# A change to a kernel

A Trainium2 kernel in Tile for eight cores. Each change is traced through the code before it is run; then its result is given, and at the end why.

## The inputs

From the reference program:

~~~python
kernel_name = 'mk_xattn_ffn_d2_seqx_r4_aa91db'
~~~

The reference program's inputs, by name, type and shape, before any split over the cores:

~~~text
x: bfloat16 [4, 512, 256]
ctx_1024: bfloat16 [4, 1024, 256]
L0_xattn_cos: bfloat16 [1024, 32]
L0_xattn_sin: bfloat16 [1024, 32]
L0_xattn_ln_lat_g: bfloat16 [256]
L0_xattn_ln_lat_b: bfloat16 [256]
L0_xattn_ln_ctx_g: bfloat16 [256]
L0_xattn_ln_ctx_b: bfloat16 [256]
L0_xattn_Wq: bfloat16 [256, 1024]
L0_xattn_Wkv: bfloat16 [256, 2048]
L0_xattn_Wo: bfloat16 [1024, 256]
L0_xattn_bo: bfloat16 [256]
L0_ffn_router_w: bfloat16 [8, 256]
L0_ffn_router_b: bfloat16 [8]
L0_ffn_expert_w: bfloat16 [8, 256, 256]
L0_ffn_expert_b: bfloat16 [8, 256]
L1_xattn_Wq: bfloat16 [256, 16, 64]
L1_xattn_bq: bfloat16 [16, 64]
L1_xattn_Wk: bfloat16 [256, 16, 64]
L1_xattn_bk: bfloat16 [16, 64]
L1_xattn_Wv: bfloat16 [256, 16, 64]
L1_xattn_bv: bfloat16 [16, 64]
L1_xattn_Wo: bfloat16 [16, 64, 256]
L1_xattn_bo: bfloat16 [256]
L1_ffn_Wq: bfloat16 [256, 512]
L1_ffn_Wk: bfloat16 [256, 512]
L1_ffn_Ws: bfloat16 [256, 40]
L1_ffn_Wd: bfloat16 [256, 40]
L1_ffn_Wv: bfloat16 [5, 256, 64]
L1_ffn_Wo: bfloat16 [5, 64, 256]
~~~

## The kernel

This version passes the check below. Parts that the changes do not touch are left out, as marked.

~~~python
import concourse.bass as bass
import concourse.tile as tile
from concourse import mybir
from concourse import replica_groups as RG
from concourse.masks import make_identity
BF = mybir.dt.bfloat16
F32 = mybir.dt.float32
U32 = mybir.dt.uint32
AF = mybir.ActivationFunctionType
ALU = mybir.AluOpType
AX = mybir.AxisListType
POOL = mybir.EngineType.Pool
EPS = 1e-5
# ... lines 14 to 33 left out
def kernel(tc, ins, outs):
    nc = tc.nc
    ins = {k: v[:] for k, v in ins.items()}
    PE, ACT, DVE, PL, SP = nc.tensor, nc.scalar, nc.vector, nc.gpsimd, nc.sync
    import contextlib
    from collections import deque
    I32 = mybir.dt.int32
    with contextlib.ExitStack() as es:
        W = es.enter_context(tc.sbuf_pool(name="w", bufs=1))
        R = es.enter_context(tc.sbuf_pool(name="r", bufs=3))
        ps = es.enter_context(tc.psum_pool(name="ps", bufs=2))
        es.enter_context(tc.manual_schedule())
        def wt(name, shape, dt=BF, tag=None):
            return W.tile(shape, dt, name=name, tag=tag or name, bufs=1)
        def pm(name, tag):
            return ps.tile([128, 512], F32, name=name, tag=tag, bufs=1)
        def pmb(name, tag):
            return ps.tile([128, 1024], BF, name=name, tag=tag, bufs=1)
        ctx = wt("ctx", [128, 4, 256])
        SP.dma_start(out=ctx[:], in_=ins["ctx_1024"][0].rearrange("(n p) d -> p n d", p=128))
        xin = wt("xin", [128, 2, 256])
        wkv0 = wt("wkv0", [128, 2, 2048], tag="A")
# ... lines 56 to 58 left out
        vrow, flat, r0 = {}, {}, 0
        for nm in ("L0_xattn_ln_ctx_g", "L0_xattn_ln_ctx_b", "L0_xattn_ln_lat_g", "L0_xattn_ln_lat_b", "L1_xattn_bq", "L1_xattn_bk", "L1_xattn_bv"):
            src = ins[nm]
# ... lines 62 to 75 left out
        SP.dma_start(out=cs[:, :, 2, :], in_=ins["L0_xattn_cos"].rearrange("(n p) d -> p n d", p=128))
        SP.dma_start(out=cs[:, :, 1, :], in_=ins["L0_xattn_sin"].rearrange("(n p) d -> p n d", p=128))
# ... lines 78 to 82 left out
        SP.dma_start(out=wkv0[:, :, 1024:1536], in_=kvsrc[:, :, 1024:1536])
        SP.dma_start(out=wkv0[:, :, 512:1024], in_=kvsrc[:, :, 512:1024])
        SP.dma_start(out=wq0[:, :, 512:1024], in_=q0src[:, :, 512:1024])
        SP.dma_start(out=wkv0[:, :, 1536:2048], in_=kvsrc[:, :, 1536:2048])
# ... lines 87 to 91 left out
        wv1 = load_w("wv1", ins["L1_xattn_Wv"].rearrange("d h k -> d (h k)"), 1024)
        ew = wt("ew", [128, 8, 2, 256], tag="B")
        SP.dma_start(out=ew[:], in_=ins["L0_ffn_expert_w"].rearrange("e (b p) d -> p e b d", p=128))
        wo0 = wt("wo0", [128, 8, 256])
        SP.dma_start(out=wo0[:], in_=ins["L0_xattn_Wo"].rearrange("(k p) f -> p k f", p=128))
        bo0 = wt("bo0", [1, 256])
        SP.dma_start(out=bo0[:], in_=ins["L0_xattn_bo"].unsqueeze(0))
        for nm in ("L1_xattn_bk", "L1_xattn_bq", "L1_xattn_bv"):
            vload(SP, nm)
        rw = wt("rw", [8, 256])
# ... lines 102 to 109 stand in the diff
        wkf = load_w("wkf", ins["L1_ffn_Wk"], 512)
        wsd = wt("wsd", [128, 2, 80])
        SP.dma_start(out=wsd[:, :, 0:40], in_=ins["L1_ffn_Ws"].rearrange("(k p) f -> p k f", p=128))
        SP.dma_start(out=wsd[:, :, 40:80], in_=ins["L1_ffn_Wd"].rearrange("(k p) f -> p k f", p=128))
# ... lines 114 to 118 left out
        SP.dma_start(out=wof[:, 0:2, :], in_=woflat[0:256, :].rearrange("(n p) f -> p n f", p=128))
        SP.dma_start(out=wof[0:64, 2, :], in_=woflat[256:320, :])
        late = {}
        def late_weights():
            late["wq1"] = a = wt("wq1", [128, 2, 1024], tag="wq")
            SP.dma_start(out=a[:], in_=ins["L1_xattn_Wq"].rearrange("(k p) h f -> p k (h f)", p=128))
            late["wo1"] = b = wt("wo1", [128, 8, 256], tag="wks")
# ... lines 126 to 136 stand in the diff
        PL.iota(iota8[:], pattern=[[1, 8]], base=0, channel_multiplier=0, allow_small_or_imprecise_dtypes=True)
# ... lines 138 to 144 stand in the diff
        k0r = [wt(f"k0r{g}", [128, 2, 512]) for g in range(4)]
        v0o = [wt(f"v0o{g}", [128, 4, 8, 65]) for g in range(2)]
        v0r = [wt(f"v0r{g}", [128, 4, 8, 65]) for g in range(2)]
        k1o = [wt(f"k1o{g}", [128, 2, 512]) for g in range(4)]
        k1r = [wt(f"k1r{g}", [128, 2, 512]) for g in range(4)]
        v1o = [wt(f"v1o{g}", [128, 4, 8, 65]) for g in range(2)]
        v1r = [wt(f"v1r{g}", [128, 4, 8, 65]) for g in range(2)]
        kfo = [wt(f"kfo{g}", [128, 4, 128]) for g in range(2)]
        kfr = [wt(f"kfr{g}", [128, 4, 128]) for g in range(2)]
        vfo = [wt(f"vfo{g}", [128, 8, 65]) for g in range(2)]
        vfr = [wt(f"vfr{g}", [128, 8, 65]) for g in range(2)]
# ... lines 156 to 163 left out
        def send(dst, src):
            s = cc.sems[sem_no[0]]
            sem_no[0] += 1
            for arm in tc.SwitchCoreId([POOL], n=128):
                cc.remote_dma(dst[:], src[:], remote_sem=s, **_route(arm, (arm.logical % 8) ^ 1))
            pending.append((dst, s))
        def recv(dst):
# ... lines 171 to 201 stand in the diff
                PE.transpose(p[:, k * 128:(k + 1) * 128], xn[:, k * 128:(k + 1) * 128], ident[:])
            return p
        def evac2(p):
            t = R.tile([128, 2, 128], BF, name="xnT", tag="xnT")
            DVE.tensor_copy(t[:], p[:, 0:256].rearrange("p (k t) -> p k t", k=2))
# ... lines 207 to 222 stand in the diff
        def swap_halves(hf, e0, e1):
            cols = slice(hf * 512, (hf + 1) * 512)
            for q, eng in ((0, e0), (1, e1)):
                for k in range(2):
# ... lines 227 to 229 left out
        swap_halves(0, ACT.copy, ACT.copy)
        PL.tensor_scalar(out=cs[:, :, 0, :], in0=cs[:, :, 1, :], scalar1=-1.0, scalar2=None, op0=ALU.mult)
        crep = wt("crep", [128, 4, 2, 4, 32])
        PL.tensor_copy(crep[:, :, 0], cs[:, :, 2, :].unsqueeze(2).to_broadcast([128, 4, 4, 32]))
# ... lines 234 to 240 stand in the diff
        DVE.tensor_scalar(out=ctxnT[:, 0, :], in0=pc[:, 0:512], scalar1=vcol("L0_xattn_ln_ctx_g", 0), scalar2=vcol("L0_xattn_ln_ctx_b", 0), op0=ALU.mult, op1=ALU.add)
        ACT.activation(out=ctxnT[:, 1, :], in_=pc[:, 512:1024], func=AF.Identity, scale=vcol("L0_xattn_ln_ctx_g", 1), bias=vcol("L0_xattn_ln_ctx_b", 1))
        ropeT = wt("ropeT", [128, 2, 512])
        pr = ps.tile([128, 2, 1024], BF, name="pr", tag="sc", bufs=2)
        for j in range(2):
            for i in range(4):
# ... lines 247 to 254 stand in the diff
            yield 1.05
            t1 = R.tile([128, 512], BF, name="t1", bufs=2)
# ... lines 257 to 263 stand in the diff
            for _ in g:
# ... lines 265 to 275 stand in the diff
            ln = R.tile([128, 256], BF, name="ln", tag="xn")
            DVE.tensor_scalar(out=ln[:], in0=xin[:, i, :], scalar1=xmv[:, i, 0:1], scalar2=rr[:, i:i + 1], op0=ALU.subtract, op1=ALU.mult)
            for k in range(2):
                PE.transpose(pl_[:, k, i * 128:(i + 1) * 128], ln[:, k * 128:(k + 1) * 128], ident[:])
        for k in range(2):
# ... lines 281 to 292 stand in the diff
                    PE.matmul(p[:, j * 256:(j + 1) * 256], wq0[:, k, pr_ * 128:(pr_ + 1) * 128], latT[:, k, :], start=(k == 0), stop=(k == 1))
            yield 0.53
            ACT.copy(q0[g][:], p[:].rearrange("p (j t) -> p j t", j=2))
        def v_task(dst, rem, lhs, w, off, hh, engs, bank):
            for i in range(4):
                p = pm("pv_", bank())
                for k in range(2):
                    PE.matmul(p[:], lhs[:, k, i * 128:(i + 1) * 128], w[:, k, off + hh * 512:off + (hh + 1) * 512], start=(k == 0), stop=(k == 1))
# ... lines 301 to 307 stand in the diff
                self.gen, self.lane, self.done, self.name = gen, lane, False, name
                tasks[name] = self
                lanes[lane].append(self)
        def step(lane):
            q = lanes[lane]
            while q:
                try:
                    return next(q[0].gen)
                except StopIteration:
                    q[0].done = True
                    q.popleft()
            return None
        def ensure(names):
            for nm in names:
                t = tasks[nm]
                n = 0
                while not t.done:
                    step(t.lane)
                    n += 1
                    assert n < 200, nm
        class Slot:
            def __init__(self, scores, cols, clip, pv, post, needs, needs_pv, rv=()):
                self.scores, self.cols, self.clip, self.pv, self.post = scores, cols, clip, pv, post
                self.needs, self.needs_pv, self.rv = needs, needs_pv, rv
                self.s = self.P = None
        def emit_scores(sl):
            ensure(sl.needs)
            sl.s = ps.tile([128, 2, 512], F32, name="s", tag="sc", bufs=2)
            sl.scores(sl.s)
        def emit_exp(sl):
            sl.P = R.tile([128, 2, 512], BF, name="P", tag="P", bufs=4)
            n = sl.cols
            ACT.activation(out=sl.P[:, :, 0:n], in_=sl.s[:, :, 0:n], func=AF.Exp, scale=0.125)
        def emit_clip(sl):
            if sl.clip:
                DVE.tensor_scalar(out=sl.P[:], in0=sl.P[:], scalar1=CLIP_LO, scalar2=CLIP_HI, op0=ALU.max, op1=ALU.min)
# ... lines 344 to 374 stand in the diff
            banks = {}
            left = {}
            out = []
            for pair, t, g in order:
                left[(pair // 2, t)] = left.get((pair // 2, t), 0) + 1
            for pair, t, g in order:
                def scores(s, pair=pair, t=t, g=g):
                    kt = (kr if g else ko)[pair // 2]
                    if g:
                        recv(kt)
                    for i in range(4):
                        for h in range(2):
                            rows = slice(64 * h, 64 * h + 64)
                            PE.matmul(s[:, h, i * 128:(i + 1) * 128], kt[rows, pair % 2, i * 128:(i + 1) * 128], q(pair, t)[rows], start=True, stop=True)
                def pv(P, pair=pair, t=t, g=g):
# ... lines 390 to 396 stand in the diff
                        recv(vt)
                    left[key] -= 1
                    for i in range(4):
                        for h in range(2):
                            PE.matmul(o[:, 2 * (pair % 2) + h, :], P[:, h, i * 128:(i + 1) * 128], vt[:, i, (pair % 4) * 2 + h, :], start=first and i == 0 and h == 0, stop=(g == 1 and i == 3), skip_group_check=True)
                def post(pair=pair, t=t):
                    key = (pair // 2, t)
                    if left[key] or (L, t, pair // 2) in normed:
                        return
                    normed.add((L, t, pair // 2))
                    o = banks[key]
                    rc = R.tile([128, 4], F32, name="rc")
                    DVE.reciprocal(out=rc[:], in_=o[:, :, 64])
                    DVE.tensor_tensor(out=on[L][t][:, 4 * (pair // 2):4 * (pair // 2) + 4, :], in0=o[:, :, 0:64], in1=rc[:].unsqueeze(2).to_broadcast([128, 4, 64]), op=ALU.mult)
                out.append(Slot(scores, 512, L == 0, pv, post, kneed(pair, t), vneed(pair)))
            return out
        ewT = wt("ewT", [128, 2, 8, 256])
# ... lines 414 to 420 stand in the diff
                            c = (k * 2 + j) * 256 + b * 128
# ... lines 422 to 428 stand in the diff
            DVE.tensor_copy(rwT[:], p[:, 0:16].rearrange("p (k e) -> p k e", k=2))
        def oproj(L, t, wo, bias, resid, tagT, tagO, res):
            oT = R.tile([128, 8, 128], BF, name="oT", tag="oT", bufs=2)
            po = None
            for g in range(4):
                while (L, t, g) not in normed:
                    yield 0.0
                p = pmb("oTp", tagT)
                for j in range(2):
                    pr_ = 2 * g + j
                    PE.transpose(p[:, j * 128:(j + 1) * 128], on[L][t][:, 2 * pr_:2 * pr_ + 2, :].rearrange("p h f -> p (h f)"), ident[:])
                yield 0.14
                DVE.tensor_copy(oT[:, 2 * g:2 * g + 2, :], p[:, 0:256].rearrange("p (k t) -> p k t", k=2))
                if tagO != tagT or g == 3:
                    if po is None:
                        po = pm("po", tagO)
                        PE.matmul(po[:, 0:256], ones[:], bias()[:], start=True, stop=False)
                    for k in (range(2 * g, 2 * g + 2) if tagO != tagT else range(8)):
                        PE.matmul(po[:, 0:256], oT[:, k, :], wo()[:, k, :], start=False, stop=(k == 7))
                    yield 0.3 if tagO != tagT else 1.2
            xo = R.tile([128, 256], F32, name="xo", tag="xres", bufs=4)
            DVE.tensor_tensor(out=xo[:], in0=po[:, 0:256], in1=resid(), op=ALU.add)
            res.append(xo)
        x1, x2, x3 = [[], []], [[], []], [[], []]
# ... lines 453 to 517 stand in the diff
            DVE.tensor_scalar(out=k1o[pr_ // 2][:, pr_ % 2, :], in0=p[:], scalar1=vcol("L1_xattn_bk", pr_), scalar2=None, op0=ALU.add)
            if pr_ % 2 == 1:
# ... lines 520 to 548 stand in the diff
            DVE.tensor_tensor(out=bo1v[:], in0=p[0:1, 0:256], in1=bo1[:], op=ALU.add)
        qf = {}
        mo = [wt(f"mo{t}", [128, 8, 5]) for t in range(2)]
        def top2(l, out, name):
# ... lines 553 to 558 left out
            DVE.tensor_tensor(out=E[:], in0=E[:], in1=tri[:].unsqueeze(1).to_broadcast([128, 8, 5, 5]), op=ALU.mult)
            DVE.tensor_tensor(out=G[:], in0=G[:], in1=E[:], op=ALU.add)
            rk = R.tile([128, 8, 5], F32, name=name + "rk", tag="rk")
            DVE.reduce_sum(out=rk[:], in_=G[:], axis=AX.X)
# ... lines 563 to 581 stand in the diff
            yield 0.95
            gl = R.tile([128, 2, 8, 5], F32, name="gl")
            DVE.tensor_copy(gl[:], pg[:, 0:80].rearrange("p (a h e) -> p a h e", a=2, e=5))
            ACT.copy(kfo[t][:], pk[:].rearrange("p (j t) -> p j t", j=4))
            send(kfr[t], kfo[t])
            xv = R.tile([128, 5, 64], BF, name="xv", bufs=2)
# ... lines 588 to 594 stand in the diff
            qf[t] = wt(f"qf{t}", [128, 4, 128], tag=f"q0_{t}")
            ACT.copy(qf[t][:], pq[:].rearrange("p (j t) -> p j t", j=4))
            mv_ = R.tile([128, 8, 5], F32, name="mv_")
            top2(gl[:, 0], mv_[:], nm + "v")
            DVE.tensor_scalar(out=sg[:], in0=sg[:], scalar1=1.0, scalar2=None, op0=ALU.add)
# ... lines 600 to 611 stand in the diff
            ACT.copy(vfo[t][:, :, 0:64], pvv[:].rearrange("p (h f) -> p h f", f=64))
# ... lines 613 to 657 stand in the diff
                    PE.matmul(p[0:n, b * 128:(b + 1) * 128], tmo[t][:, h].rearrange("p e f -> p (e f)")[:, b * 128:b * 128 + n], ident[:], start=(h == 0), stop=(h == 7))
# ... lines 659 to 665 stand in the diff
            DVE.tensor_tensor(out=yout[:, t, :], in0=po[:, 0:256], in1=x3[t][0][:], op=ALU.add)
            s = cc.sems[16 + t]
            for arm in tc.SwitchCoreId([POOL], n=128):
                cc.remote_dma(gat[:, arm.logical % 8, t, :], yout[:, t, :], remote_sem=s, **_route(arm, 0))
        def out_store(t):
            total = sum(_engines(r, 0) for r in range(8))
            for arm in tc.SwitchCoreId([POOL], n=128):
                if arm.logical % 8 == 0:
                    cc.wait_inc(cc.sems[16 + t], total, acquire=[gat[:, :, t, :]])
            SP.dma_start(out=outs[0].rearrange("b (h n p) f -> p (b h) n f", h=2, n=2)[:, :, t, :], in_=gat[:, :, t, :])
        act4 = [ACT.copy] * 4
        dve4 = [DVE.tensor_copy] * 4
        mix4 = [ACT.copy, DVE.tensor_copy] * 2
        run(q0_task(0))
# ... lines 680 to 688 stand in the diff
        for nm, g in [("v0_0", v0_task(0, act4)), ("k0_2", k0_task(2)), ("q0_1", q0_task(1)), ("k0_3", k0_task(3)),
# ... lines 690 to 698 stand in the diff
        order1 = []
        for t in range(2):
            for g_ in range(4):
                order1 += [(2 * g_, t, 0), (2 * g_ + 1, t, 0), (2 * g_, t, 1), (2 * g_ + 1, t, 1)]
        slots = attn_slots(0, order0, lambda p, t: q0[p // 2][:, p % 2, t * 128:(t + 1) * 128], k0o, k0r, v0o, v0r,
# ... lines 704 to 733 stand in the diff
~~~

## The check

Each version is built for the chip and then run in the instruction-level simulator with its race detector on. The run must end, and the outputs must be finite and agree with the reference within bounds. A version can fail by a data race, a semaphore race, a deadlock, NaN or inf, wrong values, a read of memory that it has not written, or a refusal by the build. The simulator fills memory that was never written with NaN and refuses most reads of bytes that still belong to an earlier tile. Tile gives a tile its slot at its first write; tiles of one tag take their slots in the order in which the code first writes them, while other ready work may be reordered; a deadlock over slots is found when the kernel is built.

## Change 1, to the kernel above

~~~diff
--- before.py
+++ after.py
@@ -102,8 +102,8 @@
         SP.dma_start(out=rw[:], in_=ins["L0_ffn_router_w"])
         rb = wt("rb", [1, 8])
         SP.dma_start(out=rb[:], in_=ins["L0_ffn_router_b"].unsqueeze(0))
-        eb = wt("eb", [1, 2048])
-        SP.dma_start(out=eb[:], in_=ins["L0_ffn_expert_b"].rearrange("e o -> (e o)").unsqueeze(0))
+        eb = wt("eb", [8, 256])
+        SP.dma_start(out=eb[:], in_=ins["L0_ffn_expert_b"])
         bo1 = wt("bo1", [1, 256])
         SP.dma_start(out=bo1[:], in_=ins["L1_xattn_bo"].unsqueeze(0))
         wqf = load_w("wqf", ins["L1_ffn_Wq"], 512)
@@ -126,11 +126,12 @@
             SP.dma_start(out=b[:], in_=ins["L1_xattn_Wo"].rearrange("(n a) k f -> (a k) n f", a=2))
         gat = wt("gat", [128, 8, 2, 256])
         ident = wt("ident", [128, 128])
+        DVE.memset(gat[:].bitcast(F32), 0.0)
+        epsc = wt("epsc", [128, 3], F32)
+        PL.memset(epsc[:, 0:1], EPS)
+        PL.memset(epsc[:, 1:2], EPS * EPS)
+        ACT.activation(out=epsc[:, 2:3], in_=epsc[:, 0:1], func=AF.Ln)
         make_identity(nc, ident[:])
-        DVE.memset(gat[:].bitcast(F32), 0.0)
-        warm = wt("warm", [128, 1], F32)
-        DVE.memset(warm[:], 0.0)
-        ACT.activation(out=warm[:], in_=warm[:], func=AF.Exp)
         ones = wt("ones", [1, 128])
         DVE.memset(ones[:], 1.0)
         iota8 = wt("iota8", [128, 8], F32)
@@ -138,7 +139,7 @@
         tri = wt("tri", [128, 5, 5])
         PL.memset(tri[:], 1.0)
         PL.affine_select(out=tri[:], in_=tri[:], compare_op=ALU.is_gt, fill=0.0, base=0, pattern=[[1, 5], [-1, 5]], channel_multiplier=0)
-        for i in range(9):
+        for i in range(14):
             wu = ps.tile([128, 2, 512], F32, name="wu", tag="sc", bufs=2)
             PE.matmul(wu[:, 0, :], gat[:, 0, 0, 0:128], gat[:, 1].rearrange("p n f -> p (n f)"), start=True, stop=True)
         k0o = [wt(f"k0o{g}", [128, 2, 512]) for g in range(4)]
@@ -171,31 +172,25 @@
             while any(d is dst for d, _ in pending):
                 d, s = pending.popleft()
                 cc.wait_inc(s, _engines(0, 1), acquire=[d[:]])
-        def rsqrt(vh, n, name):
-            y = R.tile([128, n], I32, name=name + "y", tag=f"ny{n}")
-            DVE.tensor_scalar(out=y[:], in0=vh.bitcast(I32), scalar1=1, scalar2=None, op0=ALU.logical_shift_right)
-            DVE.tensor_scalar(out=y[:], in0=y[:], scalar1=-1.0, scalar2=float(0x5F3759DF - 0x400000 - 2 ** 31), op0=ALU.mult, op1=ALU.add)
-            yf = y[:].bitcast(F32)
-            t = R.tile([128, n], F32, name=name + "t", tag=f"nt{n}")
-            for _ in range(3):
-                DVE.tensor_tensor(out=t[:], in0=yf, in1=yf, op=ALU.mult)
-                DVE.tensor_tensor(out=t[:], in0=t[:], in1=vh, op=ALU.mult)
-                DVE.scalar_tensor_tensor(out=yf, in0=t[:], scalar=1.5, in1=yf, op0=ALU.subtract, op1=ALU.mult)
-            return yf
+        def rsqrt(var, n, name, scale=1.0, eps=0):
+            y = R.tile([128, n], F32, name=name + "y", tag=f"ny{n}")
+            ACT.activation(out=y[:], in_=var, func=AF.Ln, scale=scale, bias=epsc[:, eps:eps + 1])
+            ACT.activation(out=y[:], in_=y[:], func=AF.Exp, scale=-0.5)
+            return y
         def stats(mv, src, n):
             for i in range(n):
                 st = R.tile([128, 6], F32, name="st", tag="st", bufs=4)
                 DVE.bn_stats(out=st[:], in_=src(i))
                 DVE.bn_aggr(out=mv[:, i, :], in_=st[:])
-        def ln_rows(src, name):
+        def ln_gen(src, name, res):
             mv = R.tile([128, 1, 2], F32, name=name + "mv", tag="mv1")
             stats(mv, lambda i: src, 1)
-            vh = R.tile([128, 1], F32, name=name + "vh", tag="vh1")
-            DVE.tensor_scalar(out=vh[:], in0=mv[:, :, 1], scalar1=EPS, scalar2=0.5, op0=ALU.add, op1=ALU.mult)
-            r = rsqrt(vh[:], 1, name)
+            yield 0
+            r = rsqrt(mv[:, :, 1], 1, name)
             xn = R.tile([128, 256], BF, name=name + "xn", tag="xn")
-            DVE.tensor_scalar(out=xn[:], in0=src, scalar1=mv[:, 0, 0:1], scalar2=r, op0=ALU.subtract, op1=ALU.mult)
-            return xn
+            DVE.tensor_scalar(out=xn[:], in0=src, scalar1=mv[:, 0, 0:1], scalar2=r[:, 0:1], op0=ALU.subtract, op1=ALU.mult)
+            res.append(xn)
+            yield 0
         def transpose2(xn, tag):
             p = pmb("pT", tag)
             for k in range(2):
@@ -207,16 +202,16 @@
             return t
         cmv = wt("cmv", [128, 4, 2], F32)
         stats(cmv, lambda i: ctx[:, i, :], 4)
-        cvh = wt("cvh", [128, 4], F32)
-        DVE.tensor_scalar(out=cvh[:], in0=cmv[:, :, 1], scalar1=EPS, scalar2=0.5, op0=ALU.add, op1=ALU.mult)
-        cr = rsqrt(cvh[:], 4, "c")
+        cr = rsqrt(cmv[:, :, 1], 4, "c")
+        xmv = wt("xmv", [128, 2, 2], F32)
+        stats(xmv, lambda i: xin[:, i, :], 2)
         ctxn = wt("ctxn", [128, 4, 256], tag="cn")
         for i in range(4):
             DVE.tensor_scalar(out=ctxn[:, i, :], in0=ctx[:, i, :], scalar1=cmv[:, i, 0:1], scalar2=cr[:, i:i + 1], op0=ALU.subtract, op1=ALU.mult)
         vc = wt("vc", [128, 32], F32)
         def vcol(nm, k):
             return vc[:, vrow[nm] + k:vrow[nm] + k + 1]
-        pv = pmb("pv", "mb")
+        pv = pmb("pv", "m1")
         PE.transpose(pv[:, 0:8], vec[0:8, :], ident[0:8, 0:8])
         ACT.copy(vc[:, 0:8], pv[:, 0:8])
         wks = wt("wks", [128, 2, 1024], tag="wks")
@@ -234,7 +229,7 @@
         for a in range(2):
             PL.tensor_copy(crep[:, :, 1, 2 * a:2 * a + 2, :], cs[:, :, 0:2, :])
         ctxnT = wt("ctxnT", [128, 2, 512])
-        pc = pmb("pc", "mc")
+        pc = pmb("pc", "m0")
         for k in range(2):
             for i in range(4):
                 PE.transpose(pc[:, k * 512 + i * 128:k * 512 + (i + 1) * 128], ctxn[:, i, k * 128:(k + 1) * 128], ident[:])
@@ -247,8 +242,8 @@
                 PE.transpose(pr[:, j, i * 128:(i + 1) * 128], crep[:, i, j].rearrange("p q f -> p (q f)"), ident[:])
         ACT.copy(ropeT[:], pr[:, :, 0:512])
         def k0_task(pr_, mov=False):
-            pa = pm("pka", "mc")
-            pb = pm("pkb", "mb")
+            pa = pm("pka", "m0")
+            pb = pm("pkb", "m1")
             for p_, w_ in ((pa, wkv0), (pb, wks)):
                 for k in range(2):
                     PE.matmul(p_[:], w_[:, k, pr_ * 128:(pr_ + 1) * 128], ctxnT[:, k, :], start=(k == 0), stop=(k == 1))
@@ -257,7 +252,7 @@
             t2 = R.tile([128, 512], BF, name="t2", bufs=2)
             DVE.tensor_tensor(out=t1[:], in0=pa[:], in1=ropeT[:, 0, :], op=ALU.mult)
             DVE.tensor_tensor(out=t2[:], in0=pb[:], in1=ropeT[:, 1, :], op=ALU.mult)
-            DVE.tensor_tensor(out=k0o[pr_ // 2][:, pr_ % 2, :], in0=t1[:], in1=t2[:], op=ALU.add)
+            (DVE if pr_ < 2 else PL).tensor_tensor(out=k0o[pr_ // 2][:, pr_ % 2, :], in0=t1[:], in1=t2[:], op=ALU.add)
             if pr_ % 2 == 1:
                 send(k0r[pr_ // 2], k0o[pr_ // 2])
         def run(g):
@@ -265,11 +260,7 @@
                 pass
         g0 = k0_task(0)
         next(g0)
-        xmv = wt("xmv", [128, 2, 2], F32)
-        stats(xmv, lambda i: xin[:, i, :], 2)
-        xvh = wt("xvh", [128, 2], F32)
-        DVE.tensor_scalar(out=xvh[:], in0=xmv[:, :, 1], scalar1=0.5 * (1.0 + EPS), scalar2=0.5 * EPS * EPS, op0=ALU.mult, op1=ALU.add)
-        rr = rsqrt(xvh[:], 2, "x")
+        rr = rsqrt(xmv[:, :, 1], 2, "x", scale=1.0 + EPS, eps=1)
         latT = wt("latT", [128, 2, 256])
         pl_ = ps.tile([128, 2, 1024], BF, name="pl", tag="sc", bufs=2)
         for i in range(2):
@@ -281,12 +272,8 @@
             ACT.activation(out=latT[:, k, :], in_=pl_[:, k, 0:256], func=AF.Identity, scale=vcol("L0_xattn_ln_lat_g", k), bias=vcol("L0_xattn_ln_lat_b", k))
         run(g0)
         q0 = [wt(f"q0_{g}", [128, 2, 256]) for g in range(4)]
-        alt = [0]
-        def nb():
-            alt[0] ^= 1
-            return "mb" if alt[0] else "mc"
         def q0_task(g):
-            p = pm("pq0", nb())
+            p = pm("pq0", "m2")
             for j in range(2):
                 pr_ = 2 * g + j
                 for k in range(2):
@@ -301,7 +288,7 @@
                 yield 0.53
                 engs[i](dst[hh][:, i, :, 0:64], p[:].rearrange("p (h f) -> p h f", f=64))
             send(rem[hh], dst[hh])
-        lanes = {"chain": deque(), "bulk": deque()}
+        lanes = {"chain": deque(), "bulk": deque(), "bulk2": deque()}
         tasks = {}
         class Task:
             def __init__(self, name, gen, lane):
@@ -344,31 +331,36 @@
         def pipeline(slots, events, budget):
             N = len(slots)
             acc = 0.0
+            rrl = [0]
             emit_scores(slots[0])
             for n in range(N + 2):
                 for f in events.get(n, ()):
                     f()
-                if n + 1 < N:
+                early = n + 1 < N and all(tasks[nm].done for nm in slots[n + 1].needs)
+                if early:
                     emit_scores(slots[n + 1])
                 if n < N:
                     emit_exp(slots[n])
+                if n >= 2 and slots[n - 2].post:
+                    slots[n - 2].post()
                 if 1 <= n <= N:
                     emit_clip(slots[n - 1])
-                if n >= 2 and slots[n - 2].post:
-                    slots[n - 2].post()
                 acc = min(acc + budget(n), 1.0)
-                c = step("chain")
-                acc -= c or 0
+                if acc > -0.5:
+                    acc -= step("chain") or 0
                 if 1 <= n <= N:
                     ensure(slots[n - 1].needs_pv)
                     slots[n - 1].pv(slots[n - 1].P)
-                c = step("chain")
-                acc -= c or 0
-                while acc > 0:
-                    c = step("bulk")
-                    if c is None:
-                        break
-                    acc -= c
+                if n + 1 < N and not early:
+                    emit_scores(slots[n + 1])
+                if acc > -0.2:
+                    acc -= step("chain") or 0
+                idle = 0
+                while acc > 0 and idle < 2:
+                    rrl[0] ^= 1
+                    c = step("bulk2" if rrl[0] else "bulk")
+                    idle = idle + 1 if c is None else 0
+                    acc -= c or 0
         on = [[wt(f"on{L}_{t}", [128, 16, 64]) for t in range(2)] for L in range(2)]
         normed = set()
         def attn_slots(L, order, q, ko, kr, vo, vr, kneed, vneed):
@@ -390,7 +382,7 @@
                     key = (pair // 2, t)
                     first = key not in banks
                     if first:
-                        banks[key] = ps.tile([128, 4, 65], F32, name="o", tag="o", bufs=2)
+                        banks[key] = ps.tile([128, 4, 65], F32, name="o", tag="o", bufs=1)
                     o = banks[key]
                     vt = (vr if g else vo)[pair // 4]
                     if g:
@@ -414,7 +406,7 @@
         rwT = wt("rwT", [128, 2, 8])
         def moe_w_task():
             for e2 in range(4):
-                p = pmb("pe", "mb")
+                p = pmb("pe", "m2")
                 for k in range(2):
                     for j in range(2):
                         for b in range(2):
@@ -422,7 +414,7 @@
                             PE.transpose(p[:, c:c + 128], ew[:, 2 * e2 + j, b, k * 128:(k + 1) * 128], ident[:])
                 yield 0.53
                 (ACT.copy if e2 % 2 else DVE.tensor_copy)(ewT[:, :, 2 * e2:2 * e2 + 2, :], p[:].rearrange("p (k j o) -> p k j o", k=2, j=2))
-            p = pmb("prw", "mb")
+            p = pmb("prw", "m2")
             for k in range(2):
                 PE.transpose(p[:, k * 8:(k + 1) * 8], rw[:, k * 128:(k + 1) * 128], ident[0:8, 0:8])
             yield 0.1
@@ -453,65 +445,83 @@
         def moe(t):
             nm = f"m{t}"
             x1_ = x1[t][0]
-            xn = ln_rows(x1_[:], nm)
-            yield 0
-            yield 0
-            p = transpose2(xn, "mc")
+            xr = []
+            yield from ln_gen(x1_[:], nm, xr)
+            p = transpose2(xr[0], "m0")
             yield 0.14
             xT = evac2(p)
-            pl = pm(nm + "pl", "mc")
+            yield 0
+            pl = pm(nm + "pl", "m1")
             PE.matmul(pl[:, 0:8], ones[:], rb[:], start=True, stop=False)
             for k in range(2):
                 PE.matmul(pl[:, 0:8], xT[:, k, :], rwT[:, k, :], start=False, stop=(k == 1))
-            yield 0.2
+            def expert(e2, tag):
+                p = pm(nm + "pe", tag)
+                for k in range(2):
+                    PE.matmul(p[:], xT[:, k, :], ewT[:, k, 2 * e2:2 * e2 + 2, :].rearrange("p e o -> p (e o)"), start=(k == 0), stop=(k == 1))
+                return p
+            acc = R.tile([128, 256], F32, name=nm + "acc", tag="xres", bufs=4)
+            def select(e2, p):
+                for j in range(2):
+                    e = 2 * e2 + j
+                    DVE.scalar_tensor_tensor(out=acc[:], in0=p[:, j * 256:(j + 1) * 256], scalar=cw[:, e:e + 1], in1=(x1_ if e == 0 else acc)[:], op0=ALU.mult, op1=ALU.add)
+            pa = expert(0, "m0")
+            yield 0.6
             lg = R.tile([128, 8], F32, name="lg")
             DVE.tensor_copy(lg[:], pl[:, 0:8])
-            def expert(e2):
-                p = pm(nm + "pe", "mc")
-                PE.matmul(p[:], ones[:], eb[:, e2 * 512:(e2 + 1) * 512], start=True, stop=False)
-                for k in range(2):
-                    PE.matmul(p[:], xT[:, k, :], ewT[:, k, 2 * e2:2 * e2 + 2, :].rearrange("p e o -> p (e o)"), start=False, stop=(k == 1))
-                return p
-            p = expert(0)
             mx = R.tile([128, 8], F32, name="mx")
             DVE.max(out=mx[:], in_=lg[:])
+            nm_ = R.tile([128, 1], F32, name="nm")
+            DVE.tensor_scalar(out=nm_[:], in0=mx[:, 0:1], scalar1=-1.0, scalar2=None, op0=ALU.mult)
             ix = R.tile([128, 8], U32, name="ix")
             DVE.max_index(out=ix[:], in_max=mx[:], in_values=lg[:])
-            nm_ = R.tile([128, 1], F32, name="nm")
-            DVE.tensor_scalar(out=nm_[:], in0=mx[:, 0:1], scalar1=-1.0, scalar2=None, op0=ALU.mult)
             ixf = R.tile([128, 1], F32, name="ixf")
             DVE.tensor_copy(ixf[:], ix[:, 0:1])
+            pb = expert(1, "m1")
+            yield 0.53
             ex = R.tile([128, 8], F32, name="ex")
             sm = R.tile([128, 1], F32, name="sm")
             ACT.activation(out=ex[:], in_=lg[:], func=AF.Exp, bias=nm_[:], accum_out=sm[:])
-            yield 0.8
             cw = R.tile([128, 8], F32, name="cw")
             DVE.reciprocal(out=sm[:], in_=sm[:])
             DVE.tensor_scalar(out=cw[:], in0=iota8[:], scalar1=ixf[:], scalar2=sm[:], op0=ALU.is_equal, op1=ALU.mult)
-            acc = R.tile([128, 256], F32, name=nm + "acc", tag="xres", bufs=4)
-            for e2 in range(4):
-                if e2:
-                    p = expert(e2)
-                    yield 0.8
-                for j in range(2):
-                    e = 2 * e2 + j
-                    DVE.scalar_tensor_tensor(out=acc[:], in0=p[:, j * 256:(j + 1) * 256], scalar=cw[:, e:e + 1], in1=(x1_ if e == 0 else acc)[:], op0=ALU.mult, op1=ALU.add)
-            x2[t].append(acc)
+            cwb = R.tile([128, 8], BF, name="cwb")
+            DVE.tensor_copy(cwb[:], cw[:])
+            select(0, pa)
+            yield 0
+            pt = pmb(nm + "cwT", "m0")
+            PE.transpose(pt[0:8, 0:128], cwb[:], ident[:])
+            select(1, pb)
+            yield 0.07
+            cwT = R.tile([8, 128], BF, name="cwT")
+            DVE.tensor_copy(cwT[:], pt[0:8, 0:128])
+            pb = expert(2, "m1")
+            yield 0.53
+            pa = expert(3, "m0")
+            select(2, pb)
+            yield 0.53
+            pb = pm(nm + "eb", "m1")
+            PE.matmul(pb[:, 0:256], cwT[:], eb[:], start=True, stop=True)
+            select(3, pa)
+            yield 0.15
+            x2_ = R.tile([128, 256], F32, name=nm + "x2", tag="xres", bufs=4)
+            DVE.tensor_tensor(out=x2_[:], in0=pb[:, 0:256], in1=acc[:], op=ALU.add)
+            x2[t].append(x2_)
         ctxT = {}
         def ctxT_task():
             ctxT["t"] = wt("ctxT", [128, 2, 512], tag="cn")
-            p = pmb("pct", "mb")
+            p = pmb("pct", "m2")
             for k in range(2):
                 for i in range(4):
                     PE.transpose(p[:, k * 512 + i * 128:k * 512 + (i + 1) * 128], ctx[:, i, k * 128:(k + 1) * 128], ident[:])
             yield 0.53
             DVE.tensor_copy(ctxT["t"][:], p[:].rearrange("p (k s) -> p k s", k=2))
-            p = pmb("pvl", "mb")
+            p = pmb("pvl", "m2")
             PE.transpose(p[:, 0:24], vecl[:], ident[0:24, 0:24])
             yield 0.1
             DVE.tensor_copy(vc[:, 8:32], p[:, 0:24])
         def k1_task(pr_):
-            p = pm("pk1", "mb")
+            p = pm("pk1", "m2")
             for k in range(2):
                 PE.matmul(p[:], wk1[:, k, pr_ * 128:(pr_ + 1) * 128], ctxT["t"][:, k, :], start=(k == 0), stop=(k == 1))
             yield 0.53
@@ -520,29 +530,35 @@
                 send(k1r[pr_ // 2], k1o[pr_ // 2])
         q1 = [wt(f"q1_{t}", [128, 8, 128]) for t in range(2)]
         def q1_gen(t):
-            xn = ln_rows(x2[t][0][:], f"l1{t}")
-            yield 0
-            yield 0
-            p = transpose2(xn, "mc")
+            xr = []
+            yield from ln_gen(x2[t][0][:], f"l1{t}", xr)
+            p = transpose2(xr[0], "m0")
             yield 0.14
             xT = evac2(p)
-            for g in range(2):
-                p = pm("pq1", "mc")
-                for j in range(4):
-                    pr_ = 4 * g + j
-                    for k in range(2):
-                        PE.matmul(p[:, j * 128:(j + 1) * 128], late["wq1"][:, k, pr_ * 128:(pr_ + 1) * 128], xT[:, k, :], start=(k == 0), stop=(k == 1))
-                yield 0.53
-                DVE.tensor_tensor(out=q1[t][:, 4 * g:4 * g + 4, :], in0=p[:].rearrange("p (j t) -> p j t", j=4), in1=vc[:, vrow["L1_xattn_bq"] + 4 * g:vrow["L1_xattn_bq"] + 4 * g + 4].unsqueeze(2).to_broadcast([128, 4, 128]), op=ALU.add)
+            yield 0
+            ps_ = [None, None]
+            for g in range(3):
+                if g < 2:
+                    p = ps_[g] = pm("pq1", f"m{g}")
+                    for j in range(4):
+                        pr_ = 4 * g + j
+                        for k in range(2):
+                            PE.matmul(p[:, j * 128:(j + 1) * 128], late["wq1"][:, k, pr_ * 128:(pr_ + 1) * 128], xT[:, k, :], start=(k == 0), stop=(k == 1))
+                if g > 0:
+                    p = ps_[g - 1]
+                    h = g - 1
+                    DVE.tensor_tensor(out=q1[t][:, 4 * h:4 * h + 4, :], in0=p[:].rearrange("p (j t) -> p j t", j=4), in1=vc[:, vrow["L1_xattn_bq"] + 4 * h:vrow["L1_xattn_bq"] + 4 * h + 4].unsqueeze(2).to_broadcast([128, 4, 128]), op=ALU.add)
+                if g < 2:
+                    yield 0.53
         def chain0(t):
-            yield from oproj(0, t, lambda: wo0, lambda: bo0, lambda: xin[:, t, :], "mc", "mc", x1[t])
+            yield from oproj(0, t, lambda: wo0, lambda: bo0, lambda: xin[:, t, :], "m0", "m0", x1[t])
             yield from moe(t)
             yield from q1_gen(t)
         bo1v = wt("bo1v", [1, 256])
         def bias1_task():
             bvb = wt("bvb", [128, 8])
             DVE.tensor_copy(bvb[:], vc[:, vrow["L1_xattn_bv"]:vrow["L1_xattn_bv"] + 8])
-            p = pm("pbo", "mb")
+            p = pm("pbo", "m2")
             for k in range(8):
                 PE.matmul(p[0:1, 0:256], bvb[:, k:k + 1], late["wo1"][:, k, :], start=(k == 0), stop=(k == 7))
             yield 1.05
@@ -563,19 +579,20 @@
             DVE.tensor_scalar(out=out, in0=rk[:], scalar1=1.5, scalar2=None, op0=ALU.is_lt)
         def ffn_gen(t, tb):
             nm = f"f{t}"
-            xn = ln_rows(x3[t][0][:], nm)
-            yield 0
-            yield 0
-            p = transpose2(xn, "mc")
+            xr = []
+            yield from ln_gen(x3[t][0][:], nm, xr)
+            p = transpose2(xr[0], "m0")
             yield 0.14
             xT = evac2(p)
-            pk = pm(nm + "pk", tb)
+            if t == 0:
+                yield 0
+            pg = pm(nm + "pg", "m0")
+            for k in range(2):
+                PE.matmul(pg[:, 0:80], xT[:, k, :], wsd[:, k, :], start=(k == 0), stop=(k == 1))
+            pk = pm(nm + "pk", "m1")
             for j in range(4):
                 for k in range(2):
                     PE.matmul(pk[:, j * 128:(j + 1) * 128], wkf[:, k, j * 128:(j + 1) * 128], xT[:, k, :], start=(k == 0), stop=(k == 1))
-            pg = pm(nm + "pg", "mc")
-            for k in range(2):
-                PE.matmul(pg[:, 0:80], xT[:, k, :], wsd[:, k, :], start=(k == 0), stop=(k == 1))
             px = pg[:, 128:448]
             for k in range(2):
                 PE.matmul(px, xT[:, k, :], wvf[:, k].rearrange("p e f -> p (e f)"), start=(k == 0), stop=(k == 1))
@@ -588,7 +605,7 @@
             ACT.copy(xv[:], px.rearrange("p (e f) -> p e f", e=5))
             sg = R.tile([128, 8, 5], F32, name="sg")
             ACT.activation(out=sg[:], in_=gl[:, 0], func=AF.Exp, scale=-1.0)
-            pq = pm(nm + "pq", tb)
+            pq = pm(nm + "pq", "m1")
             for j in range(4):
                 for k in range(2):
                     PE.matmul(pq[:, j * 128:(j + 1) * 128], wqf[:, k, j * 128:(j + 1) * 128], xT[:, k, :], start=(k == 0), stop=(k == 1))
@@ -600,12 +617,17 @@
             DVE.reciprocal(out=sg[:], in_=sg[:])
             wv = R.tile([128, 8, 5], BF, name="wv")
             DVE.tensor_tensor(out=wv[:], in0=sg[:], in1=mv_[:], op=ALU.mult)
+            wvf_ = R.tile([128, 8, 5], F32, name="wvf_", tag="rk")
+            if t == 1:
+                DVE.tensor_tensor(out=wvf_[:], in0=sg[:], in1=mv_[:], op=ALU.mult)
             yield 0.53
             tmp = R.tile([128, 5, 8, 64], BF, name="tmpv", bufs=1)
-            for e in (4, 0, 1, 2, 3):
+            for h in range(8 if t == 1 else 0):
+                ACT.mul(tmp[:, 3, h, :], xv[:, 3, :], wvf_[:, h, 3:4])
+            for e in ((4, 0, 1, 2) if t == 1 else (4, 0, 1, 2, 3)):
                 (PL if e == 4 else DVE).tensor_tensor(out=tmp[:, e], in0=xv[:, e, :].unsqueeze(1).to_broadcast([128, 8, 64]), in1=wv[:, :, e].unsqueeze(2).to_broadcast([128, 8, 64]), op=ALU.mult)
             yield 0
-            pvv = pm(nm + "pvv", "mc")
+            pvv = pm(nm + "pvv", "m0")
             for e in range(5):
                 PE.matmul(pvv[:], ident[:], tmp[:, e].rearrange("p h f -> p (h f)"), start=(e == 0), stop=(e == 4))
             yield 1.3
@@ -613,45 +635,53 @@
             send(vfr[t], vfo[t])
             top2(gl[:, 1], mo[t][:], nm + "o")
         def chain1(t, tagO, tb):
-            yield from oproj(1, t, lambda: late["wo1"], lambda: bo1v, lambda: x2[t][0][:], "mc", tagO, x3[t])
+            yield from oproj(1, t, lambda: late["wo1"], lambda: bo1v, lambda: x2[t][0][:], "m0", tagO, x3[t])
             yield from ffn_gen(t, tb)
         tmo = {}
         fbank = {}
-        def ffn_slot(pair, t, kh):
+        def ffn_slot(units):
             def scores(s):
-                recv(kfr[kh])
-                for i, kt in enumerate((kfo[kh], kfr[kh])):
+                for u, (pair, t, kh) in enumerate(units):
+                    recv(kfr[kh])
+                    for i, kt in enumerate((kfo[kh], kfr[kh])):
+                        for h in range(2):
+                            rows = slice(64 * h, 64 * h + 64)
+                            c = (2 * u + i) * 128
+                            PE.matmul(s[:, h, c:c + 128], kt[rows, pair, :], qf[t][rows, pair, :], start=True, stop=True)
+            def bank(pair, t):
+                key = t if pair < 3 else 2
+                return key, (2 * pair if pair < 3 else 2 * t)
+            def pv(P):
+                for u, (pair, t, kh) in enumerate(units):
+                    key, c = bank(pair, t)
+                    first = key not in fbank
+                    if first:
+                        fbank[key] = ps.tile([128, 6, 65], F32, name=f"fo{key}", tag=("o", "m2", "m1")[key], bufs=1)
+                    o = fbank[key]
+                    recv(vfr[kh])
+                    for i, vt in enumerate((vfo[kh], vfr[kh])):
+                        for h in range(2):
+                            b = (2 * u + i) * 128
+                            PE.matmul(o[:, c + h, :], P[:, h, b:b + 128], vt[:, 2 * pair + h, :], start=first and i == 0 and h == 0, stop=(kh == 1 and i == 1), skip_group_check=True)
+            def post():
+                for pair, t, kh in units:
+                    if kh == 0:
+                        continue
+                    if t not in tmo:
+                        tmo[t] = wt(f"tmo{t}", [128, 8, 5, 64], tag="AB"[t])
+                    key, c = bank(pair, t)
+                    o = fbank[key]
+                    rc = R.tile([128, 2], F32, name="rcf")
+                    DVE.reciprocal(out=rc[:], in_=o[:, c:c + 2, 64])
+                    nf = R.tile([128, 2, 64], BF, name="nf")
+                    DVE.tensor_tensor(out=nf[:], in0=o[:, c:c + 2, 0:64], in1=rc[:].unsqueeze(2).to_broadcast([128, 2, 64]), op=ALU.mult)
                     for h in range(2):
-                        rows = slice(64 * h, 64 * h + 64)
-                        PE.matmul(s[:, h, i * 128:(i + 1) * 128], kt[rows, pair, :], qf[t][rows, pair, :], start=True, stop=True)
-            def pv(P):
-                key = t if pair < 3 else 2
-                first = key not in fbank
-                if first:
-                    fbank[key] = ps.tile([128, 6, 65], F32, name="fo", tag="o", bufs=2) if key < 2 else ps.tile([128, 6, 65], F32, name="fo3", tag="mb", bufs=1)
-                o = fbank[key]
-                c = 2 * pair if pair < 3 else 2 * t
-                recv(vfr[kh])
-                for i, vt in enumerate((vfo[kh], vfr[kh])):
-                    for h in range(2):
-                        PE.matmul(o[:, c + h, :], P[:, h, i * 128:(i + 1) * 128], vt[:, 2 * pair + h, :], start=first and i == 0 and h == 0, stop=(kh == 1 and i == 1), skip_group_check=True)
-            def post():
-                if kh == 0:
-                    return
-                if t not in tmo:
-                    tmo[t] = wt(f"tmo{t}", [128, 8, 5, 64], tag="AB"[t])
-                o = fbank[t if pair < 3 else 2]
-                c = 2 * pair if pair < 3 else 2 * t
-                rc = R.tile([128, 2], F32, name="rcf")
-                DVE.reciprocal(out=rc[:], in_=o[:, c:c + 2, 64])
-                mr = R.tile([128, 2, 5], F32, name="mr")
-                DVE.tensor_tensor(out=mr[:], in0=mo[t][:, 2 * pair:2 * pair + 2, :], in1=rc[:].unsqueeze(2).to_broadcast([128, 2, 5]), op=ALU.mult)
-                for h in range(2):
-                    DVE.tensor_tensor(out=tmo[t][:, 2 * pair + h], in0=o[:, c + h, 0:64].unsqueeze(1).to_broadcast([128, 5, 64]), in1=mr[:, h, :].unsqueeze(2).to_broadcast([128, 5, 64]), op=ALU.mult)
-            return Slot(scores, 256, False, pv, post, [f"chain1_{kh}", f"chain1_{t}"], [])
+                        (PL if pair == 0 else DVE).tensor_tensor(out=tmo[t][:, 2 * pair + h], in0=nf[:, h, :].unsqueeze(1).to_broadcast([128, 5, 64]), in1=mo[t][:, 2 * pair + h, :].unsqueeze(2).to_broadcast([128, 5, 64]), op=ALU.mult)
+            need = [f"chain1_{kh}" for _, _, kh in units] + [f"chain1_{t}" for _, t, _ in units]
+            return Slot(scores, 256 * len(units), False, pv, post, need, [])
         yout = wt("yout", [128, 2, 256])
         def ffn_out(t):
-            p = pm("pcT", "mc")
+            p = pm("pcT", "m0")
             for b in range(3):
                 n = 128 if b < 2 else 64
                 for h in range(8):
@@ -659,7 +689,7 @@
             cT = R.tile([128, 3, 128], BF, name="cT")
             ACT.copy(cT[:, 0:2, :], p[:, 0:256].rearrange("p (b t) -> p b t", b=2))
             DVE.tensor_copy(cT[0:64, 2, :], p[0:64, 256:384])
-            po = pm("pfo", "mc")
+            po = pm("pfo", "m0" if t == 0 else "o")
             for b in range(3):
                 n = 128 if b < 2 else 64
                 PE.matmul(po[:, 0:256], cT[0:n, b, :], wof[0:n, b, :], start=(b == 0), stop=(b == 2))
@@ -680,9 +710,9 @@
         run(k0_task(1))
         swap_halves(1, PL.tensor_copy, PL.tensor_copy)
         def v0_task(hh, engs):
-            return v_task(v0o, v0r, ctxnT, wkv0, 1024, hh, engs, nb)
+            return v_task(v0o, v0r, ctxnT, wkv0, 1024, hh, engs, lambda: "m2")
         def v1_task(hh, engs):
-            return v_task(v1o, v1r, ctxT["t"], wv1, 0, hh, engs, lambda: "mb")
+            return v_task(v1o, v1r, ctxT["t"], wv1, 0, hh, engs, lambda: "m2")
         def late_task():
             late_weights()
             yield 0
@@ -690,9 +720,9 @@
                       ("k0_4", k0_task(4)), ("q0_2", q0_task(2)), ("v0_1", v0_task(1, act4)), ("k0_5", k0_task(5)),
                       ("k0_6", k0_task(6)), ("q0_3", q0_task(3)), ("k0_7", k0_task(7)), ("late", late_task()),
                       ("ctxT", ctxT_task()), ("moew", moe_w_task())]:
-            Task(nm, g, "bulk")
+            Task(nm, g, "bulk" if nm.startswith("k0") else "bulk2")
         tasks["k0_0"] = tasks["k0_1"] = tasks["q0_0"] = Done = type("D", (), {"done": True})
-        order0 = [(0, 0, 0), (1, 0, 0), (0, 1, 0), (1, 1, 0), (0, 0, 1), (1, 0, 1), (0, 1, 1), (1, 1, 1)]
+        order0 = [(0, 0, 0), (1, 0, 0), (0, 0, 1), (1, 0, 1), (0, 1, 0), (1, 1, 0), (0, 1, 1), (1, 1, 1)]
         for t in range(2):
             for g_ in range(1, 4):
                 order0 += [(2 * g_, t, 0), (2 * g_ + 1, t, 0), (2 * g_, t, 1), (2 * g_ + 1, t, 1)]
@@ -704,30 +734,32 @@
                            lambda p, t: [f"k0_{p | 1}", f"q0_{p // 2}"], lambda p: [f"v0_{p // 4}"])
         slots += attn_slots(1, order1, lambda p, t: q1[t][:, p, :], k1o, k1r, v1o, v1r,
                             lambda p, t: [f"k1_{p | 1}", f"chain0_{t}"], lambda p: [f"v1_{p // 4}"])
-        slots += [ffn_slot(p, 0, 0) for p in range(3)]
-        nA = len(slots)
-        slots += [ffn_slot(3, 0, 0)] + [ffn_slot(p, 1, 0) for p in range(4)]
-        slots += [ffn_slot(p, 0, 1) for p in range(4)] + [ffn_slot(p, 1, 1) for p in range(4)]
+        units = [(p, 0, 0) for p in range(4)] + [(p, 1, 0) for p in range(4)] + [(p, 0, 1) for p in range(4)] + [(p, 1, 1) for p in range(4)]
+        slots += [ffn_slot(units[0:2]), ffn_slot(units[2:3])]
+        slots += [ffn_slot(units[i:i + 2]) for i in range(3, 16, 2)]
         def at_L0B():
             Task("chain0_0", chain0(0), "chain")
             for p in range(4):
-                Task(f"k1_{p}", k1_task(p), "bulk")
-            Task("bias1", bias1_task(), "bulk")
+                Task(f"k1_{p}", k1_task(p), "bulk2")
+            Task("bias1", bias1_task(), "bulk2")
         def add_v1_0():
-            Task("v1_0", v1_task(0, mix4), "bulk")
+            Task("v1_0", v1_task(0, mix4), "bulk2")
         def at_L1A():
             Task("chain0_1", chain0(1), "chain")
             for p in range(4, 8):
-                Task(f"k1_{p}", k1_task(p), "bulk")
-            Task("v1_1", v1_task(1, mix4), "bulk")
+                Task(f"k1_{p}", k1_task(p), "bulk2")
+            Task("v1_1", v1_task(1, mix4), "bulk2")
         def at_L1B():
-            Task("chain1_0", chain1(0, "mc", "mc"), "chain")
-            Task("chain1_1", chain1(1, "mb", "mb"), "chain")
-        def flushA():
-            ensure(["chain1_0"])
-        events = {17: [lambda: ensure(["late"]), at_L0B], 20: [lambda: ensure(["ctxT"]), add_v1_0], 26: [at_L1A], 46: [at_L1B]}
-        pipeline(slots, events, lambda n: 0.9 if n < 20 else 0.55)
-        for t in range(2):
-            ffn_out(t)
-        for t in range(2):
-            out_store(t)
+            Task("chain1_0", chain1(0, "m0", "m0"), "chain")
+            Task("chain1_1", chain1(1, "m1", "m1"), "chain")
+        def fo(t):
+            def g():
+                ffn_out(t)
+                yield 0
+            Task(f"ffo{t}", g(), "chain")
+        events = {1: [lambda: ensure(["v0_0", "k0_3"])], 17: [lambda: ensure(["k0_7", "late"]), at_L0B], 20: [lambda: ensure(["ctxT"]), add_v1_0], 26: [at_L1A], 46: [at_L1B], 72: [lambda: fo(0)]}
+        pipeline(slots, events, lambda n: 0.75 if n < 20 else 0.6)
+        ensure(["ffo0"])
+        ffn_out(1)
+        out_store(0)
+        out_store(1)
~~~

### Trace

**Step 1. The diff in order.**
- `eb` goes from [1, 2048] to [8, 256].
- `epsc` [128, 3] replaces `warm`, and the `gat` memset moves up. Warm-up matmuls go from 9 to 14.
- `rsqrt` becomes Ln then Exp on ACT. `ln_rows` becomes the generator `ln_gen`.
- PSUM tags `mb`/`mc` become `m0`/`m1`/`m2`, and `o` drops to one buffer.
- k0 adds for `pr_ >= 2` move to Pool.
- The bulk lane splits into `bulk` (k0) and `bulk2` (the rest).
- `pipeline` posts before the clip, and emits scores late when their needs are unfinished.
- `moe` adds the bias through a K=8 matmul. `acc` and `x2_` both use tag `xres`.
- `ffn_gen` forms one product on ACT when t is 1.
- `ffn_slot` takes unit lists. `order0` is regrouped. `ffo0` is started at n=72.

**Step 2. PSUM space.** `sc` is 2×512 F32 = 4096 B, two banks, times two buffers = 4. `o`, `m0`, `m1` and `m2` are one each, so the total is 8 of 8. Every printed allocation of `o` and the m tags says or implies `bufs=1`. No printed use of `mb` or `mc` survives. The sum fits exactly.

**Step 3. Can a single `o` buffer block itself?** New `order0` begins (0,0,0),(1,0,0),(0,0,1),(1,0,1), then (0,1,0). Key (0,0) covers slots 0–3 and key (0,1) slots 4–7. Key (0,1) is first written by pv of slot 4, at n=5. At n=5 `slots[n - 2].post()` is slot 3's, where `left[key]` is 0, and it stands before `slots[n - 1].pv`. So the reader of the old bank is emitted before the new bank's first write. Later groups and `order1` also use one key per four consecutive slots. Slot 63 posts at n=65, and slot 64's pv, which opens `fo0` in `o`, follows in the same trip. No two keys overlap.

**Step 4. Does `late` take the `wks` slot before the last k0 reads it?** `wo1` has tag `wks`, k0 tasks read `wks`, and they are now in separate lanes.
- n=0: acc .75. `bulk2` starts v0_0 (.53), `bulk` starts k0_2 (1.05), acc −.83.
- n=1: `ensure(["v0_0", "k0_3"])` leaves q0_1 and k0_4 in flight; acc −.08.
- n=2: q0_2, k0_5, acc −.91. n=4: first v0_1 part, k0_6, acc −.99.
- n=6: v0_1 second part. n=7: k0_7 starts. n=8: v0_1 third part.
- n=9: the `bulk` step finishes k0_7; then the fourth v0_1 part and q0_3 start.
- n=10: q0_3 finishes and `late` runs.

So k0_7 is emitted before `late`, and q0_3, the last reader of tag `wq`, is too. The event at 17 merely confirms both.

**Step 5. Are `rwT`, `ewT`, `ctxT` and `bo1v` written before their readers?** Continuing: ctxT starts at n=10 and finishes at n=11, moew runs n=11 to n=14 and ends there. `moe(0)` cannot begin until (0,0,3) is in `normed`, whose slots 16–19 post by n=21. `bias1` precedes `v1_0` in the `bulk2` FIFO, and layer 1's first pv ensures `v1_0`, long before `chain1_0` reads `bo1v`. The writers come first.

**Step 6. Sharing of m0, m1, m2.** k0 tasks hold m0 and m1 between their two halves; `ensure(["k0_7", "late"])` ends them before `chain0_0` exists. Afterwards only the FIFO `chain` lane uses m0/m1, until `fo2`. All of `bulk2` uses m2 one task at a time. In `moe`:
- m0 holds the transpose, pa(0), pt, pa(3).
- m1 holds pl, pb(1), pb(2), pb(bias).

Each is read (`evac2`, `select(0, pa)`, the `cwT` copy; `lg`, `select(1, pb)`, `select(2, pb)`) before the next allocation. `q1_gen` puts g=0 on m0 after `evac2` and g=1 on m1, each evacuated one trip later. In `ffn_gen`, pk on m1 is copied to `kfo` before pq, and pg is read into `gl` and `xv` before pvv.

**Step 7. Could `fo2` on m1 or `fo1` on m2 take a bank a task holds?** Slots 64 and 65 carry units 0–2, all t=0, kh=0, pair<3, so only `o`. Slot 66 carries (3,0,0) and (0,1,0), whose needs include `chain1_1`. It is not early at n=65, so it is emitted after post(63) put (1,1,3) in `normed`; the ensure can terminate. Its pv follows at n=67. m1 is free then, and `bulk2` was drained by v1_1. A bank's first matmul alone has `start`, and other columns find clear bits and overwrite; the Trainium skill's PSUM page states that one flagged matmul clears the whole bank on its quadrants, so this idiom holds.

**Step 8. `xres` with four buffers.** First writes run x1_0, acc0, x2_0, x1_1, acc1, x2_1, x3_0, x3_1. Would x3_0 need x2_0's slot, which the same instruction reads as `resid()`? Under strict rotation it would. Slots come from a free pool at first write, however: acc1 can use x1_0's slot, x2_1 can use acc0's. At x3_0 only x2_0 and x2_1 are live, so two slots are free; at x3_1, x2_1 and x3_0 are live. At most four are ever live. This stays the thinnest place.

**Step 9. Values.** The old input was 0.5(var+EPS), the halved Newton form; now exp(−0.5·ln(var+EPS)) is the same function. For x, `scale=1.0 + EPS, eps=1` gives (1+EPS)·var+EPS², matching the old 0.5 forms. `epsc` columns 0 and 1 are set by Pool memsets before use. `y` is a tile, sliced [:, i:i+1]. The bias is cwT [8,128] transposed times eb [8,256], the weighted expert bias; only the bf16 rounding of the weight is new. `mo` times normalised `nf` equals the old `mr` product.

**Step 10. Operands.** Pool's new adds read `t1`, `t2`, `nf` and `mo`, all SBUF. `ACT.mul` takes an F32 [128,1] scale, which ACTIVATE allows; `wvf_` is written by DVE under t==1, and for t==0 it is never touched. Two-unit scores use columns up to 3·128+128 = 512, with exp over 256 or 512.

**Step 11. Exchanges and tail.** Sends still number 4+2+4+2+2+2 = 16, in the same order on every core. Each needed task finishes with its send before a `recv` seeks it, and Pool's waits follow their sends. Unit 11, the last of t=0, is in slot 70 and posts at n=72, before the chain step that runs `ffn_out(0)`. `ffn_out(1)` uses `o` after `fo0` was read. Lines 156–163, the setup of `cc`, are left out.

**Step 12. Weighing.** No fault was followed to a failure. The riskiest new access is `wo1` written into the `wks` slot from a separate lane, closed by the order in step 4 and `ensure(["k0_7", "late"])`; next is `xres`, which rests on free-pool allocation. The forecast is a pass.

Verdict before the run: it passes the check (chance of passing: 86 in 100).

### Result

The version passed the check.

## Why change 1 passed

A near version deadlocked:

~~~text
concourse.bass_interp.DeadlockException: Deadlock detected!
 Core 0 deadlocked waiting for Sem97 (barrier_Pool_Activation_PE_DVE_SP_release), sem=0 is_ge 1 in instruction I-9741
 Core 0 deadlocked waiting for Sem97 (barrier_Pool_Activation_PE_DVE_SP_release), sem=0 is_ge 1 in instruction I-9743
~~~

From that version to this one:

~~~diff
--- before.py
+++ after.py
@@ -758,6 +758,8 @@
                 yield 0
             Task(f"ffo{t}", g(), "chain")
-        events = {1: [lambda: ensure(["v0_0", "k0_3"])], 17: [lambda: ensure(["k0_7", "late"]), at_L0B], 20: [lambda: ensure(["ctxT"]), add_v1_0], 26: [at_L1A], 46: [at_L1B], 73: [lambda: fo(0)], 75: [lambda: fo(1)]}
+        events = {1: [lambda: ensure(["v0_0", "k0_3"])], 17: [lambda: ensure(["k0_7", "late"]), at_L0B], 20: [lambda: ensure(["ctxT"]), add_v1_0], 26: [at_L1A], 46: [at_L1B], 72: [lambda: fo(0)]}
         pipeline(slots, events, lambda n: 0.75 if n < 20 else 0.6)
+        ensure(["ffo0"])
+        ffn_out(1)
         out_store(0)
         out_store(1)
~~~

The easiest thing to lose was the second half of the output. `order0` and `order1` give 32 slots each, and the two `slots += [ffn_slot` lines add 2 + 7, so N is 73. `for n in range(N + 2)` therefore ends at n=74.

The near version put `lambda: fo(1)` under key 75, which `events.get(n, ())` never reaches. `ffn_out(1)` is then never emitted, and nothing is sent on `cc.sems[17]`. Yet `out_store(1)` still runs `cc.wait_inc` on that semaphore for core 0. By a settled fact of the tools, that line only declares a count, but the later store from `gat` waits for it, and so does the end of the kernel. The message shows Core 0 stuck at the release of a barrier over five engines, likely the closing one, which an engine held by that count would never reach; it names no data semaphore.

The passing version moves `fo(0)` from 73, which was also inside the range, to 72, and emits `ffn_out(1)` directly after `pipeline`. That is also after slot 72, the last, posts at n=74. `ensure(["ffo0"])` covers a chain step that the `acc > -0.5` and `acc > -0.2` tests skip. Both counts are thus produced before they are awaited. The rule comes from the code and from that settled fact.

On a chip. No chip run of this version is shown, and a pass in the simulator leaves that open.

The trace in hindsight. The forecast was right. Step 11 came nearest: it placed `ffn_out(0)` at n=72 and `ffn_out(1)` later, but never counted N = 73 or matched `out_store` against the sends on `cc.sems[16 + t]`.

Step 11 is false in "Pool's waits follow their sends": `cc.wait_inc` here executes nothing on Pool; the later readers of the acquired buffer wait. Step 10 also misnames an operation: Pool's new instruction that reads `nf` and `mo` is a multiply, not an add.

The recounts of banks, lanes, slots and the 16 sends hold. Step 8 rested on free-pool slots, since rotation would give `x3_0` the slot of `x2_0`; the pass settles that this build did not deadlock there. Step 11 set aside the left-out setup of `cc`.

To carry over. When a change schedules work by trip number, count the trips and check that every keyed event falls inside them, and that each declared semaphore count still has its sender emitted.
